# A change to a kernel

A Trainium2 kernel in raw Bass. Each change is traced through the code before it is run; then its result is given, and at the end why.

## The inputs

The reference program's inputs, by name, type and shape:

~~~text
x: float32 [8, 128, 128]
ctx_1024: float32 [8, 128, 128]
mask_Bx1xSxS2_if1: int32 [8, 1, 128, 128]
mask_BxSx1_ff1: float32 [8, 128, 1]
L0_xattn_Wv: float32 [128, 128]
L0_xattn_bv: float32 [128]
L0_xattn_Wk: float32 [128, 128]
L0_xattn_bk: float32 [128]
L0_xattn_Wq: float32 [128, 128]
L0_xattn_bq: float32 [128]
L0_xattn_Wo: float32 [128, 128]
L0_xattn_bo: float32 [128]
L0_xattn_rel_emb: float32 [128, 128]
L0_ffn_clip_x: float32 [1]
L0_ffn_clip_down: float32 [1]
L0_ffn_w_gate: float32 [352, 128]
L0_ffn_w_up: float32 [352, 128]
L0_ffn_w_down: float32 [128, 352]
L1_xattn_wq_w: float32 [128, 128]
L1_xattn_wq_b: float32 [128]
L1_xattn_wk_w: float32 [128, 128]
L1_xattn_wk_b: float32 [128]
L1_xattn_wv_w: float32 [128, 128]
L1_xattn_wv_b: float32 [128]
L1_xattn_wo_w: float32 [128, 128]
L1_xattn_wo_b: float32 [128]
L1_ffn_wqkv: float32 [2, 128, 1536]
L1_ffn_q_scale: float32 [2, 64]
L1_ffn_k_scale: float32 [2, 64]
L1_ffn_wo: float32 [2, 512, 128]
L1_ffn_ln_g: float32 [2, 128]
L1_ffn_ln_b: float32 [2, 128]
L1_ffn_w1: float32 [2, 128, 682]
L1_ffn_b1: float32 [2, 682]
L1_ffn_w2: float32 [2, 341, 128]
L1_ffn_b2: float32 [2, 128]
~~~

## The kernel

This version passes the check below. Parts that the changes do not touch are left out, as marked.

~~~python
from contextlib import ExitStack
import numpy as np
import concourse.bass as bass
from concourse import mybir
F32 = mybir.dt.float32
BF16 = mybir.dt.bfloat16
I32 = mybir.dt.int32
ALU = mybir.AluOpType
ACT = mybir.ActivationFunctionType
AX = mybir.AxisListType
P = 128
NB = 8
T = NB * P
H, D = 16, 8
G, HG = 2, 8
LH, LD = 8, 64
FT0 = (128, 128, 96)
I0 = sum(FT0)
FT1 = (128, 128, 85)
HID = sum(FT1)
QC = 8
NCH = P // QC
RING = 4
EPS = 1e-5
MASKED = -float(2 ** 66)
BANDED = -float(2 ** 100)
MAGIC = 12582912.0
QMAX = 127.0
SOFT = 1.0 / float(np.sqrt(np.float32(D)))
C_IDENT, C_SHIFT, C_BAND, C_ROWMASK, C_ROT, C_END = 0, 128, 256, 384, 392, 392 + 256
A_WQ, A_WK, A_WV, A_WO, A_BV, A_BO, A_BQK, A_REL, A_AM, A_END = 0, 256, 512, 640, 768, 896, 1024, 1028, 1028 + 512, 1548
Q_WG, Q_WU, Q_WD, Q_CLIP, Q_END = 0, 384, 768, 1120, 1122
F_QKV, F_WO, F_W1, F_W2, F_B1, F_B2, F_LN, F_SC, F_END = 0, 1536, 2048, 2730, 3114, 3120, 3248, 3250, 3250 + 128
def cross_attention_pack(wq, wk, wv, wo, bq, bk, bv, bo, rel=None, am=None):
    twice = lambda w: np.stack([w.reshape(P, G, 64)] * 2, 2).reshape(P, 256)
    col = lambda b: np.concatenate([b.reshape(G, 64).T] * 2, 0)
    row = lambda b: np.broadcast_to(b, (P, P))
    parts = [twice(wq), twice(wk), wv, wo, row(bv), row(bo), col(bq), col(bk)]
    if rel is not None:
        at = np.clip(np.clip(np.arange(256) - 127, -64, 64) + 64, 0, 127)
        ext = rel[at].T.reshape(G, 64, 256)
        parts += [np.concatenate([ext[g], ext[g]], 0) for g in range(G)] + [am]
    return np.ascontiguousarray(np.concatenate(parts, 1))
# ... lines 44 to 62 left out
def build(nc, x_d, ctxT_d, maskT_d, const_d, l0_d, ffn0_d, l1_d, f_d, out_d):
    with ExitStack() as stack:
        def sb(name, shape, dt=F32):
            return stack.enter_context(nc.sbuf_tensor(name, [P, *shape], dt))
        sems = {}
        def sem(name):
            if name not in sems:
                sems[name] = stack.enter_context(nc.semaphore(name))
            return sems[name]
        X = sb("X", [NB, P])
        Z = sb("Z", [NB, P])
        Y = sb("Y", [NB, P])
        ctxT = sb("ctxT", [T])
        YT = sb("YT", [T])
        const = sb("const", [C_END])
        w_x = sb("w_x", [A_END])
# ... lines 79 to 85 left out
        stA = sb("stA", [G, T], BF16)
        stB = sb("stB", [G, T], BF16)
        relA = sb("relA", [G, 256], BF16)
        relB = sb("relB", [G, 256], BF16)
# ... lines 90 to 92 left out
        RSIZE = RING * 3 * NB * QC * HG
        ring = blk16[:, 0:RSIZE].rearrange("p (r b n q h) -> p r b n q h", r=RING, b=3, n=NB, q=QC)
        part1 = blk16[:, RSIZE:RSIZE + 3 * T].rearrange("p (b t) -> p b t", b=3)
        full = sb("full", [2 * G, T])
        rest = sb("rest", [T])
        V = sb("V", [NB, H, D + 1])
        St = sb("St", [2, 512])
        PT = sb("PT", [HG * NB * P])
        mneg = sb("mneg", [2, 4], BF16)
        O = sb("O", [NB, P])
        OT = sb("OT", [NB, P])
        left_b = O[:, 0:4, :].rearrange("p n q -> p (n q)").bitcast(BF16)
# ... lines 105 to 113 left out
        w_x1 = w_f0[:, 0:A_REL]
# ... lines 115 to 140 left out
        def view(base, at, *shape):
            size = int(np.prod(shape))
            names = "abcd"[:len(shape)]
            v = base[:, at:at + size]
            return v if len(shape) == 1 else v.rearrange(f"p ({' '.join(names)}) -> p {' '.join(names)}",
                                                         **dict(zip(names, shape)))
        big = PT[:, :]
# ... lines 148 to 153 left out
        HG_ = view(big, 4096, 3, T)
# ... lines 155 to 157 left out
        R = view(blkf, 0, 2, T)
        SQ = view(blkf, 4096, T)
        T2 = view(blkf, 5120, T)
        QT = view(blkf, 6144, 2, 4, P)
        KT = view(blkf, 7168, 2, 4, P)
        VL = view(blkf, 9216, 3, LH, LD + 1)
        LO = view(blkf, 10776, 2, 512)
        LOT = full[:, 0, 0:512].rearrange("p (a b) -> p a b", a=4)
        hT = full[:, 1, :].rearrange("p (n t) -> p n t", n=NB)
        ps = stack.enter_context(nc.psum_tensor("ps", [P, 8, 512], F32))
        block = stack.enter_context(nc.Block())
        @block.sync
        def _(sp):
            sp.dma_start(X[:, :, :], x_d).then_inc(sem("x_in"), 16)
            sp.dma_start(const[:, :], const_d).then_inc(sem("const_in"), 16)
            sp.dma_start(ctxT[:, :], ctxT_d).then_inc(sem("ctx_in"), 16)
            sp.dma_start(w_x[:, :], l0_d).then_inc(sem("l0_in"), 16)
            sp.dma_start(maskT, maskT_d).then_inc(sem("mask_in"), 16)
            sp.dma_start(w_f0[:, :], ffn0_d).then_inc(sem("ffn0_in"), 16)
            sp.dma_start(w_f[:, 0, :], f_d[0]).then_inc(sem("f_in"), 16)
            sp.dma_start(w_f[:, 1, :], f_d[1]).then_inc(sem("f_in"), 16)
            sp.wait_ge(sem("wq"), 7)
            sp.dma_start(w_x1, l1_d).then_inc(sem("l1_in"), 16)
            sp.wait_ge(sem("result"), 1)
            sp.dma_start(out_d, Z[:, :, :]).then_inc(sem("stored"), 16)
            sp.wait_ge(sem("stored"), 16)
        @block.tensor
        def _(pe):
            mm, tr = nc.tensor.matmul, nc.tensor.transpose
            def add(out, l, r, start=False):
                return mm(out, l, r, start=start, stop=False, skip_group_check=True)
            def transpose_norm(k):
                for n in range(NB):
                    pe.wait_ge(sem("y"), NB * k + n + 1)
                    i = tr(ps[:, 6 + n // 4, (n % 4) * P:(n % 4 + 1) * P], Y[:, n, :], ident)
                    if n % 4 == 3:
                        i.then_inc(sem("yT_ps"), 1)
            def project(wx, w, src, g, which):
                for c in range(2):
                    i = mm(ps[:, 2 * which + c, :], wx[:, w + P * g:w + P * (g + 1)],
                           src[:, 512 * c:512 * (c + 1)], start=True, stop=True)
                i.then_inc(sem("proj_ps"), 1)
            def values(a):
                for n in range(NB):
                    i = mm(ps[:, 4 + n // 4, (n % 4) * P:(n % 4 + 1) * P], ctxT[:, P * n:P * (n + 1)],
                           (w_x, w_x1)[a][:, A_WV:A_WV + P], start=(n % 4 == 0), stop=True, skip_group_check=True)
                i.then_inc(sem("v_ps"), 1)
            def output_projection(a):
                for n in range(NB):
                    if n % 4 == 0:
                        pe.wait_ge(sem("o_norm"), 4 * a + 3 + n // 4)
                    i = tr(ps[:, n // 4, (n % 4) * P:(n % 4 + 1) * P], O[:, n, :], ident)
                    if n % 4 == 3:
                        i.then_inc(sem("oT_ps"), 1)
                for n in range(NB):
                    if n % 4 == 0:
                        pe.wait_ge(sem("oT"), 2 * a + n // 4 + 1)
                    i = mm(ps[:, 2 + n // 4, (n % 4) * P:(n % 4 + 1) * P], OT[:, n, :],
                           (w_x, w_x1)[a][:, A_WO:A_WO + P], start=(n % 4 == 0), stop=True, skip_group_check=True)
                    if n % 4 == 3:
                        i.then_inc(sem("wo_ps"), 1)
            pe.wait_ge(sem("ctx_in"), 16)
            pe.wait_ge(sem("l0_in"), 16)
            project(w_x, A_WK, ctxT, 0, 0)
            project(w_x, A_WK, ctxT, 1, 1)
            values(0)
            pe.wait_ge(sem("const_in"), 16)
            transpose_norm(0)
            pe.wait_ge(sem("yT"), 2)
            for g in range(G):
                pe.wait_ge(sem("proj"), g + 1)
                project(w_x, A_WQ, YT, g, g)
            def score_chunk(c):
                g, q = c // NCH, (c % NCH) * QC
                if c >= 4:
                    pe.wait_ge(sem("expd"), c - 3)
                pe.wait_ge(sem("ring"), c + 1)
                bank = ps[:, c % 4, :].rearrange("p (n q h) -> p n q h", q=QC, n=NB)
                add(bank, ident_b[:, :], pen_b[:, :, q:q + QC].rearrange("p n (q o) -> p n q o", o=1)
                    .to_broadcast([P, NB, QC, HG]), start=True)
                for n in range(NB):
                    for st, b in ((stA, 0), (stA, 1), (stB, 2)):
                        add(bank[:, n, :, :], st[:, g, P * n:P * (n + 1)], ring[:, c % RING, b, n, :, :])
                for i in range(QC):
                    off = 127 - (q + i)
                    for rl, b in ((relA, 0), (relA, 1), (relB, 2)):
                        last = add(bank[:, :, i, :], rl[:, g, off:off + P], ring[:, c % RING, b, :, i, :])
                last.then_inc(sem("scores"), 1)
            def turn_chunk(c):
                pe.wait_ge(sem("st_copied"), c + 1)
                if c >= 2:
                    pe.wait_ge(sem("chunk_max"), c - 1)
                for j in range(4):
                    i = tr(ps[:, 4 + c % 2, P * j:P * (j + 1)], St[:, c % 2, P * j:P * (j + 1)], ident)
                i.then_inc(sem("turned"), 1)
            def shift_chunk(c):
                pe.wait_ge(sem("chunk_max"), c + 1)
                for j in range(4):
                    i = add(ps[:, c % 4, P * j:P * (j + 1)],
                            mneg[:, c % 2, j:j + 1].to_broadcast([P, P]), negid_b[:, :])
                i.then_inc(sem("shifted"), 1)
            def weigh_values(w, n):
                g, q = w // 2, 64 * (w % 2)
                if n == 0:
                    pe.wait_ge(sem("expd"), NCH // 2 * (w + 1))
                if n % 4 == 0 and w == 2:
                    pe.wait_ge(sem("o_norm"), n // 4 + 1)
# ... lines 265 to 268 left out
                for h in range(HG):
                    i = mm(o[:, n % 4, h, :], pt[:, h, n, q:q + 64], V[:, n, HG * g + h, :],
                           start=(n % 4 == 0 and h == 0), stop=True, skip_group_check=True)
                if n % 4 == 3:
                    i.then_inc(sem("o_ps"), 1)
            pe.wait_ge(sem("consts_b"), 1)
            pe.wait_ge(sem("penalties"), 1)
            for c in range(G * NCH + NB + 2):
                if c < G * NCH:
                    score_chunk(c)
                if 1 <= c <= G * NCH:
                    turn_chunk(c - 1)
                if 2 <= c < G * NCH + 2:
                    shift_chunk(c - 2)
                if c >= NCH // 2 + 2:
                    weigh_values((c - 2) // NB - 1, (c - 2) % NB)
            output_projection(0)
            pe.wait_ge(sem("res_added"), 2)
            pe.wait_ge(sem("l1_in"), 16)
            for g in range(G):
                project(w_x1, A_WK, ctxT, g, g)
            pe.wait_ge(sem("proj"), 6)
            for m in range(2):
                for t, r in enumerate(FT0):
# ... lines 293 to 302 left out
            i.then_inc(sem("wqT_ps"), 1)
            mm(ps[:, 3, 0:P], wsc[:, 6:7].to_broadcast([P, P]), ident, start=True, stop=True).then_inc(sem("sdrow_ps"), 1)
            transpose_norm(1)
            def spread_max(k):
                pe.wait_ge(sem("pmax"), k + 1)
                tr(ps[0:1, 5, 0:P], pmax[:, k:k + 1], ident).then_inc(sem("pmaxT"), 1)
                pe.wait_ge(sem("gmax"), k + 1)
                mm(ps[:, 5, P:P + 1], ones[0:1, :], gmax[0:1, k:k + 1], start=True, stop=True).then_inc(sem("spread"), 1)
            spread_max(0)
            pe.wait_ge(sem("wqT"), 2)
# ... lines 313 to 338 left out
            def scores1(u):
                g, n = u // NB, u % NB
                if u == 0:
                    pe.wait_ge(sem("proj"), 8)
                if n == 0:
                    pe.wait_ge(sem("st_set"), 4 + g)
                if n % 4 == 0:
                    pe.wait_ge(sem("blocks"), 1 + 2 * g + n // 4)
# ... lines 347 to 353 left out
            def turn1(u):
                pe.wait_ge(sem("exp1"), u + 1)
                if u == 0:
                    pe.wait_ge(sem("v"), 2)
                for c in range(2):
                    if u >= 1:
                        pe.wait_ge(sem("pt1"), 2 * (u - 1) + c + 1)
                    for j in range(4):
                        i = tr(ps[:, 4 + c, P * j:P * (j + 1)], S1[:, u % 2, P * (4 * c + j):P * (4 * c + j + 1)], ident)
                    i.then_inc(sem("turned1"), 1)
# ... lines 364 to 376 left out
            U = G * NB
# ... lines 378 to 385 left out
            for l in range(2):
                W = w_f[:, l, :]
                for n in range(NB):
                    pe.wait_ge(sem("z"), n + 1 if l == 0 else 2 * NB + n // 4 + 1)
                    i = tr(ps[:, 6 + n // 4, (n % 4) * P:(n % 4 + 1) * P], Z[:, n, :], ident)
                    if n % 4 == 3:
# ... lines 392 to 396 left out
                def qkv(n):
                    pe.wait_ge(sem("zT"), 2 * l + n // 4 + 1)
                    if n >= 1:
                        pe.wait_ge(sem("qkv_read"), b + n)
                        pe.wait_ge(sem("rotated"), b + n)
                    for c in range(3):
                        i = mm(ps[:, c, :], hT[:, n, :], W[:, F_QKV + 512 * c:F_QKV + 512 * (c + 1)], start=True, stop=True)
                    i.then_inc(sem("qkv_ps"), 1)
                def turn_qk(n):
                    pe.wait_ge(sem("rope"), b + n + 1)
                    if n == 0:
                        pe.wait_ge(sem("zT"), 2 * l + 2)
                    elif n >= 2:
                        pe.wait_ge(sem("lo_norm"), b + n - 1)
                    else:
                        pe.wait_ge(sem("kT"), b + n)
                    for c in range(2):
                        for j in range(4):
                            i = tr(ps[:, 5 + c, P * j:P * (j + 1)], R[:, n % 2, P * (4 * c + j):P * (4 * c + j + 1)], ident)
                    i.then_inc(sem("qkT_ps"), 1)
                def score(n):
                    pe.wait_ge(sem("kT"), b + n + 1)
                    if n >= 1:
                        pe.wait_ge(sem("lexp"), b + n)
                    for c in range(2):
                        add(ps[:, 3 + c, :], ident_b[:, :],
                            band_b[:, :].rearrange("p (o k) -> p o k", o=1).to_broadcast([P, 4, P]), start=True)
                    for h in range(LH):
                        d, j = 64 * (h % 2), h // 2
                        i = add(ps[:, 3 + h % 2, P * j:P * (j + 1)], QT[d:d + 64, n % 2, j, :], KT[d:d + 64, n % 2, j, :])
                    i.then_inc(sem("lscores"), 1)
                def shift(n):
                    pe.wait_ge(sem("lmax"), b + n + 1)
                    for c in range(2):
                        i = add(ps[:, 3 + c, :], ident_b[:, :],
                                lneg[:, n % 2, 4 * c:4 * c + 4].rearrange("p (h o) -> p h o", o=1).to_broadcast([P, 4, P]))
                    i.then_inc(sem("lshifted"), 1)
                def turn_o(n):
                    pe.wait_ge(sem("lo_norm"), b + n + 1)
                    if n >= 1:
                        pe.wait_ge(sem("z"), zb + n)
                    for j in range(4):
                        i = tr(ps[:, 7, P * j:P * (j + 1)], LO[:, n % 2, P * j:P * (j + 1)], ident)
                    i.then_inc(sem("loT_ps"), 1)
                def project_o(n):
                    pe.wait_ge(sem("loT"), b + n + 1)
                    for j in range(4):
                        i = mm(ps[:, 7, 0:P], LOT[:, j, :], W[:, F_WO + P * j:F_WO + P * (j + 1)], start=(j == 0), stop=(j == 3))
                    i.then_inc(sem("lwo_ps"), 1)
                def turn_p(n):
                    pe.wait_ge(sem("lexp"), b + n + 1)
                    if n + 1 < NB:
                        pe.wait_ge(sem("kT"), b + n + 2)
                    for c in range(2):
                        for j in range(4):
                            i = tr(ps[:, 5 + c, P * j:P * (j + 1)], S1[:, n % 2, P * (4 * c + j):P * (4 * c + j + 1)], ident)
                        i.then_inc(sem("pT_ps"), 1)
                def weigh(n):
                    pe.wait_ge(sem("qkv_read"), b + n + 1)
                    for h in range(LH):
                        if h % 4 == 0:
                            pe.wait_ge(sem("p_turned"), 2 * (b + n) + h // 4 + 1)
                        s = 2 * (h % 4) + h // 4
                        i = mm(ps[:, 5 + h // 4, 65 * (h % 4):65 * (h % 4 + 1)], P1[:, n % 2, P * h:P * (h + 1)],
                               VL[:, n % 3, s, :], start=(h % 4 == 0), stop=True, skip_group_check=True)
                    i.then_inc(sem("lo_ps"), 1)
# ... lines 463 to 482 left out
                pe.wait_ge(sem("z"), zb + NB)
                mm(ps[:, 0, :].rearrange("p (n e) -> p n e", n=NB), const[:, C_SHIFT:C_SHIFT + P], Z[:, :, 64:128],
                   start=True, stop=True).then_inc(sem("shift_ps"), 1)
                transpose_norm(3 + l)
                pe.wait_ge(sem("yT"), 2 * (4 + l))
                for u in range(6):
# ... lines 489 to 491 left out
                    for m in range(2):
                        i = mm(ps[0:r, 1 + 2 * (u % 2) + m, :], W[:, F_W1 + HID * m + P * t:F_W1 + HID * m + P * t + r],
                               YT[:, 512 * c:512 * (c + 1)], start=True, stop=True)
                    i.then_inc(sem("w1_ps"), 1)
                for n in range(NB):
                    if n % 4 == 0:
                        pe.wait_ge(sem("ghid"), 6 * l + 3 * (n // 4) + 3)
                    for t, r in enumerate(FT1):
                        i = mm(ps[:, 5 if n < 4 else 0, (n % 4) * P:(n % 4 + 1) * P], HG_[0:r, t, P * n:P * (n + 1)],
                               W[0:r, F_W2 + P * t:F_W2 + P * (t + 1)], start=(n % 4 == 0 and t == 0), stop=(t == 2),
                               skip_group_check=True)
# ... lines 503 to 505 left out
        def _(dve):
            v = nc.vector
            done = [0]
            def step(i):
                i.then_inc(sem("dve_steps"), 1)
                done[0] += 1
            def settle():
                dve.wait_ge(sem("dve_steps"), done[0])
            def norm(k, src, dst, name):
                for n in range(NB):
                    step(v.bn_stats(stats[:, n, :], src[:, n, :]))
                settle()
                for n in range(NB):
                    step(v.bn_aggr(mv[:, n, :], stats[:, n, :]))
                settle()
                v.tensor_scalar(ve[:, :], mv[:, :, 1], EPS, None, ALU.add).then_inc(sem("ln_var"), 1)
                dve.wait_ge(sem("ln_var"), k + 1)
                dve.wait_ge(sem("ln_root"), k + 1)
                newton(ve[:, :], r0[:, :], nt, rstd[:, :])
                for n in range(NB):
                    v.tensor_scalar(dst[:, n, :], src[:, n, :], mv[:, n, 0:1], rstd[:, n:n + 1],
                                    ALU.subtract, ALU.mult).then_inc(sem(name), 1)
            def newton(x, r, tmp, out):
                step(v.tensor_tensor(tmp[:, 0, :], r, r, ALU.mult))
                settle()
                step(v.scalar_tensor_tensor(tmp[:, 1, :], tmp[:, 0, :], -0.5, x, ALU.mult, ALU.mult))
                settle()
                step(v.scalar_tensor_tensor(out, tmp[:, 1, :], 1.5, r, ALU.add, ALU.mult))
                settle()
            def split_stationary(f, A, B, C):
                one, left = left_b[:, 0:C], rest[:, 0:C]
                if C < T:
                    step(v.tensor_copy(A, f))
                    settle()
                step(v.tensor_tensor(left, f, A, ALU.subtract))
                settle()
                step(v.tensor_copy(one, left))
                settle()
                step(v.tensor_tensor(B, left, one, ALU.subtract))
                settle()
                step(v.tensor_copy(B[64:128], A[64:128]))
                settle()
                i = v.tensor_copy(A[64:128], one[64:128])
                return i
            def split_moving_step(f, g, k):
                p = (part, part1)[g][:, :, :]
                if k == 0:
                    step(v.tensor_copy(p[:, 0, :], f))
                elif k == 1:
                    step(v.tensor_tensor(rest[:, :], f, p[:, 0, :], ALU.subtract))
                elif k == 2:
                    step(v.tensor_copy(p[:, 1, :], rest[:, :]))
                elif k == 3:
                    step(v.tensor_tensor(p[:, 2, :], rest[:, :], p[:, 1, :], ALU.subtract))
                else:
                    step(v.tensor_copy(p[0:64, 2, :], p[0:64, 0, :]))
            def split_moving(f, g=0):
                for k in range(5):
                    split_moving_step(f, g, k)
                    settle()
            def set_ring(c):
                g, q = c // NCH, (c % NCH) * QC
                for b in range(3):
                    src = (part, part1)[g][:, b, :].rearrange("p (n t o) -> p n t o", n=NB, o=1)[:, :, q:q + QC, :]
                    keep = const[:, C_ROWMASK:C_ROWMASK + HG].rearrange("p (x y h) -> p x y h", x=1, y=1)
                    i = v.tensor_tensor(ring[:, c % RING, b, :, :, :], src.to_broadcast([P, NB, QC, HG]),
                                        keep.to_broadcast([P, NB, QC, HG]), ALU.mult)
                    if b < 2:
                        step(i)
                    else:
                        i.then_inc(sem("ring"), 1)
            def set_blocks(half, lo, hi):
                for k in range(lo, hi):
                    b, h = divmod(k, HG)
                    src = part[:, b, :].rearrange("p (n t) -> p n t", n=NB)
                    n, t = slice(4 * half, 4 * half + 4), slice(0, P)
                    i = v.tensor_scalar(blk[:, b, h, n, t], src[:, n, t],
                                        const[:, C_ROWMASK + h:C_ROWMASK + h + 1], None, ALU.mult)
                    if k < 3 * HG - 1:
                        step(i)
                    else:
                        i.then_inc(sem("blocks"), 1)
            def take_values(a):
                dve.wait_ge(sem("v_ps"), a + 1)
                for c in range(2):
                    i = v.tensor_tensor(V[:, 4 * c:4 * c + 4, :, 0:D],
                                        ps[:, 4 + c, :].rearrange("p (n h d) -> p n h d", n=4, h=H),
                                        (w_x, w_x1)[a][:, A_BV:A_BV + P].rearrange("p (o h d) -> p o h d", o=1, h=H)
                                        .to_broadcast([P, 4, H, D]), ALU.add)
                    if c == 0:
                        step(i)
                i.then_inc(sem("v"), 1)
            def divide(a, g, c):
                dve.wait_ge(sem("o_ps") if a == 0 else sem("weighed1"), 4 * g + 3 + c if a == 0 else 8 * g + 4 * c + 4)
                o = ps[:, 6 + c, 0:288].rearrange("p (n h d) -> p n h d", n=4, h=HG)
                r = rec[:, 4 * c:4 * c + 4, :]
                step(v.reciprocal(r, o[:, :, :, D]))
                settle()
                if a == 0:
                    step(v.tensor_tensor(r, r, w_x[:, A_AM + 4 * c:A_AM + 4 * c + 4].rearrange("p (n o) -> p n o", o=1)
                                         .to_broadcast([P, 4, HG]), ALU.mult))
                    settle()
                v.tensor_tensor(O[:, 4 * c:4 * c + 4, 64 * g:64 * (g + 1)].rearrange("p n (h d) -> p n h d", h=HG),
                                o[:, :, :, 0:D], r.rearrange("p n (h o) -> p n h o", o=1).to_broadcast([P, 4, HG, D]),
                                ALU.mult).then_inc(sem("o_norm"), 1)
            def add_projection(a):
                dve.wait_ge(sem("bias_added"), a + 1)
                for c in range(2):
                    dve.wait_ge(sem("wo_ps"), 2 * a + c + 1)
                    x = X[:, 4 * c:4 * c + 4, :]
                    v.tensor_tensor(x, ps[:, 2 + c, :].rearrange("p (n e) -> p n e", n=4), x, ALU.add)\
                        .then_inc(sem("res_added"), 1)
                dve.wait_ge(sem("res_added"), 4 * a + 2)
            def quantise(src, inv, tmp, out, name=None):
                step(v.tensor_scalar(tmp, src, inv, MAGIC, ALU.mult, ALU.add))
                settle()
                step(v.tensor_scalar(tmp, tmp, MAGIC - QMAX - 1.0, MAGIC + QMAX, ALU.max, ALU.min))
                settle()
                i = v.tensor_scalar(out, tmp, MAGIC, None, ALU.subtract)
                i.then_inc(sem(name), 1) if name else step(i)
            def quantise_weight(k):
                if k == 0:
                    dve.wait_ge(sem("ffn0_in"), 16)
                r = P if k == 6 else FT0[k % 3]
                src = w_f0[:, Q_WD:Q_WD + I0] if k == 6 else w_f0[0:r, Q_WG + P * k:Q_WG + P * (k + 1)]
                out = wd_i[:, :] if k == 6 else wq_i[0:r, k // 3, k % 3, :]
                tmp = wtmp[:, :] if k == 6 else wtmp[0:r, 0:P]
                sc, inv = wsc[0:r, k:k + 1], winv[0:r, k:k + 1]
                step(v.tensor_reduce(sc, src, AX.X, ALU.max, apply_absolute_value=True))
                settle()
                step(v.tensor_scalar(sc, sc, 1.0 / QMAX, None, ALU.mult))
                settle()
                step(v.reciprocal(inv, sc))
                settle()
                quantise(src, inv, tmp, out, "wq")
# ... lines 641 to 646 left out
            dve.wait_ge(sem("const_in"), 16)
            step(v.tensor_copy(ident_b[:, :], ident))
            step(v.tensor_scalar(negid_b[:, :], ident, -1.0, None, ALU.mult))
            v.tensor_copy(band_b[:, :], const[:, C_BAND:C_BAND + P]).then_inc(sem("consts_b"), 1)
            dve.wait_ge(sem("l0_in"), 16)
            split_stationary(w_x[:, A_REL:A_REL + 512], relA[:, :, :].rearrange("p g j -> p (g j)"),
                             relB[:, :, :].rearrange("p g j -> p (g j)"), 512).then_inc(sem("st_set"), 1)
            for g in range(G):
                dve.wait_ge(sem("proj"), g + 1)
                split_stationary(full[:, g, :], stA[:, g, :], stB[:, g, :], T).then_inc(sem("st_set"), 1)
            dve.wait_ge(sem("st_set"), 3)
            take_values(0)
            dve.wait_ge(sem("proj"), 3)
            split_moving(full[:, 2, :])
            for c in range(RING - 1):
                set_ring(c)
            for c in range(G * NCH):
                if c in (NCH + 8, NCH + 10):
                    divide(0, 0, (c - NCH - 8) // 2)
                dve.wait_ge(sem("turned"), c + 1)
                if c >= 2:
                    dve.wait_ge(sem("shifted"), c - 1)
                v.tensor_reduce(mneg[:, c % 2, :], ps[:, 4 + c % 2, :].rearrange("p (j k) -> p j k", j=4),
                                AX.X, ALU.max).then_inc(sem("chunk_max"), 1)
                if c + RING - 1 < G * NCH:
                    if c >= 1:
                        dve.wait_ge(sem("scores"), c)
                    if c + RING - 1 == NCH:
                        settle()
                    set_ring(c + RING - 1)
                if 6 <= c < 11:
                    if c == 6:
                        dve.wait_ge(sem("proj"), 4)
                    settle()
                    split_moving_step(full[:, 3, :], 1, c - 6)
                if 22 <= c < 29:
                    quantise_weight(c - 22)
            for c in range(2):
                divide(0, 1, c)
            add_projection(0)
            dve.wait_ge(sem("proj"), 5)
            split_moving(full[:, 0, :])
            norm(1, X, Y, "y")
            dve.wait_ge(sem("clip_exp"), 1)
            step(v.tensor_scalar(sig[:, :], clipe[:, :], 1.0, None, ALU.add))
            dve.wait_ge(sem("y"), 2 * NB)
            v.tensor_reduce(pmax[:, 0:1], Y[:, :, :], AX.XY, ALU.max, apply_absolute_value=True).then_inc(sem("pmax"), 1)
            settle()
            step(v.reciprocal(sig[:, :], sig[:, :]))
            def activation_scale(k):
                dve.wait_ge(sem("pmaxT"), k + 1)
                v.tensor_reduce(gmax[0:1, k:k + 1], ps[0:1, 5, 0:P], AX.X, ALU.max).then_inc(sem("gmax"), 1)
                dve.wait_ge(sem("spread"), k + 1)
                settle()
                step(v.tensor_scalar(asc[:, k:k + 1], ps[:, 5, P:P + 1], sig[:, k:k + 1], 1.0 / QMAX, ALU.mult, ALU.mult))
                settle()
                step(v.reciprocal(ainv[:, k:k + 1], asc[:, k:k + 1]))
                settle()
# ... lines 705 to 707 left out
            dve.wait_ge(sem("yT"), 4)
            quantise(YT[:, :], ainv[:, 0:1], qtmp[:, 0, :], xq, "xq")
            for u in range(6):
                c, t, r = u // 3, u % 3, FT0[u % 3]
# ... lines 712 to 716 left out
                step(v.tensor_reduce(hmax[0:r, u:u + 1], h, AX.X, ALU.max, apply_absolute_value=True))
            settle()
            v.tensor_reduce(pmax[:, 1:2], hmax[:, :], AX.X, ALU.max).then_inc(sem("pmax"), 1)
            activation_scale(1)
            for t, r in enumerate(FT0):
                quantise(HID0[0:r, t, :], ainv[0:r, 1:2], qtmp[0:r, t, :], hq[0:r, t, :], "hq" if t == 2 else None)
            settle()
            for c in range(2):
                dve.wait_ge(sem("down_ps"), c + 1)
                dve.wait_ge(sem("wqT"), 4)
                t = qtmp[:, 0, 512 * c:512 * (c + 1)].rearrange("p (n e) -> p n e", n=4)
                x = X[:, 4 * c:4 * c + 4, :]
                step(v.scalar_tensor_tensor(t, ps[:, 6 + c, :].rearrange("p (n e) -> p n e", n=4), asc[:, 1:2],
                                            sdrow[:, :].rearrange("p (o e) -> p o e", o=1).to_broadcast([P, 4, P]),
                                            ALU.mult, ALU.mult))
                settle()
                v.tensor_tensor(x, t, x, ALU.add).then_inc(sem("res_added"), 1)
            dve.wait_ge(sem("res_added"), 4)
            norm(2, X, Y, "y")
            set_blocks(0, 0, 24)
            dve.wait_ge(sem("proj"), 7)
            split_stationary(full[:, 2, :], stA[:, 0, :], stB[:, 0, :], T).then_inc(sem("st_set"), 1)
            take_values(1)
            for u in range(G * NB):
                s = ps[:, 2 * (u % 2):2 * (u % 2) + 2, :].rearrange("p b (h k) -> p (b h) k", k=P)
                dve.wait_ge(sem("scores1"), u + 1)
                step(v.tensor_reduce(m1[:, u % 2, :], s, AX.X, ALU.max))
                settle()
                if u >= 2:
                    dve.wait_ge(sem("turned1"), 2 * (u - 1))
                v.tensor_tensor(S1[:, u % 2, :].rearrange("p (h k) -> p h k", h=HG), s,
                                m1[:, u % 2, :].rearrange("p (h o) -> p h o", o=1).to_broadcast([P, HG, P]),
                                ALU.subtract).then_inc(sem("less_max"), 1)
                if u < 3:
                    set_blocks(1, 8 * u, 8 * u + 8)
                if u == 3:
                    dve.wait_ge(sem("blocks"), 2)
                    split_moving(full[:, 1, :])
                if 4 <= u < 7:
                    if u == 4:
                        dve.wait_ge(sem("scores1"), 4)
                    set_blocks(0, 8 * (u - 4), 8 * (u - 3))
                if u == 5:
                    dve.wait_ge(sem("proj"), 8)
                    split_stationary(full[:, 3, :], stA[:, 1, :], stB[:, 1, :], T).then_inc(sem("st_set"), 1)
                if 8 <= u < 11:
                    if u == 8:
                        dve.wait_ge(sem("scores1"), NB)
                    set_blocks(1, 8 * (u - 8), 8 * (u - 7))
                if u >= 6 and (u - 6) % 4 == 0:
                    divide(1, (u - 6) // 8, (u - 6) // 4 % 2)
# ... lines 768 to 770 left out
            for l in range(2):
                b, zb = NB * l, NB + 10 * l
                W = w_f[:, l, :]
# ... lines 774 to 795 left out
                def unit_norm(n):
                    dve.wait_ge(sem("root"), b + n + 1)
                    newton(ss[:, :], lr0[:, :], lnt, lr[:, :])
                    r = R[:, n % 2, :].rearrange("p (h j) -> p h j", j=LD)
                    v.tensor_tensor(r, r, lr[:, :].rearrange("p (h o) -> p h o", o=1).to_broadcast([P, 2 * LH, LD]),
                                    ALU.mult).then_inc(sem("rope"), 1)
# ... lines 802 to 805 left out
                def add_output(n):
                    dve.wait_ge(sem("lwo_ps"), b + n + 1)
                    v.tensor_tensor(Z[:, n, :], ps[:, 7, 0:P], Z[:, n, :], ALU.add).then_inc(sem("z"), 1)
                def divide_output(n):
                    dve.wait_ge(sem("lo_ps"), b + n + 1)
                    o = ps[:, 5:7, 0:260].rearrange("p b (h d) -> p b h d", h=4)
                    step(v.reciprocal(lrec[:, :].rearrange("p (b h) -> p b h", b=2), o[:, :, :, LD]))
                    settle()
                    if n >= 2:
                        dve.wait_ge(sem("loT_ps"), b + n - 1)
                    v.tensor_tensor(LO[:, n % 2, :].rearrange("p (h b d) -> p b h d", b=2, h=4), o[:, :, :, 0:LD],
                                    lrec[:, :].rearrange("p (b h o) -> p b h o", b=2, h=4).to_broadcast([P, 2, 4, LD]),
                                    ALU.mult).then_inc(sem("lo_norm"), 1)
# ... lines 819 to 843 left out
                for c in range(2):
                    dve.wait_ge(sem("w2_ps"), 2 * l + c + 1)
                    z = Z[:, 4 * c:4 * c + 4, :]
                    i = v.tensor_tensor(z, ps[:, 5 * (1 - c), :].rearrange("p (n e) -> p n e", n=4), z, ALU.add)
                    i.then_inc(sem("z") if l == 0 or c == 0 else sem("result"), 1)
        @block.scalar
        def _(act):
            a = nc.scalar.activation
            done = [0]
            def step(i):
                i.then_inc(sem("act_steps"), 1)
                done[0] += 1
            def settle():
                act.wait_ge(sem("act_steps"), done[0])
            def root(x, tmp, out, name):
                step(a(tmp, x, ACT.Ln))
                settle()
                a(out, tmp, ACT.Exp, scale=-0.5).then_inc(sem(name), 1)
            def norm_root(k):
                act.wait_ge(sem("ln_var"), k + 1)
                root(ve[:, :], lnv[:, :], r0[:, :], "ln_root")
            def take_projection(k, w, slot, bank, bias, first=None):
                act.wait_ge(sem("proj_ps"), k + 1)
                src = ps[:, bank:bank + 2, :].rearrange("p b c -> p (b c)")
                if first is not None:
                    step(a(first, src, ACT.Identity, bias=w[:, bias:bias + 1]))
                a(full[:, slot, :], src, ACT.Identity, bias=w[:, bias:bias + 1]).then_inc(sem("proj"), 1)
            def take_norm(k, scale=1.0, bias=0.0):
                for c in range(2):
                    act.wait_ge(sem("yT_ps"), 2 * k + c + 1)
                    a(YT[:, 512 * c:512 * (c + 1)], ps[:, 6 + c, :], ACT.Identity, bias=bias, scale=scale)\
                        .then_inc(sem("yT"), 1)
            def take_output(k):
                for c in range(2):
                    act.wait_ge(sem("oT_ps"), 2 * k + c + 1)
                    a(OT[:, 4 * c:4 * c + 4, :], ps[:, c, :].rearrange("p (n e) -> p n e", n=4), ACT.Copy)\
                        .then_inc(sem("oT"), 1)
            roots = "natural_log_exp_and_others"
            nc.scalar.preload_act_table_set(roots)
            norm_root(0)
            act.wait_ge(sem("l0_in"), 16)
            take_projection(0, w_x, 0, 0, A_BQK + 2, stA[:, 0, :])
            take_projection(1, w_x, 1, 2, A_BQK + 3, stA[:, 1, :])
            take_norm(0)
            take_projection(2, w_x, 2, 0, A_BQK)
            take_projection(3, w_x, 3, 2, A_BQK + 1)
            pt = PT[:, :].rearrange("p (h n q) -> p h n q", h=HG, n=NB)
            for i in range(G * NCH + 2):
                if i < G * NCH:
                    act.wait_ge(sem("scores"), i + 1)
                    if i >= 2:
                        act.wait_ge(sem("turned"), i - 1)
                    a(St[:, i % 2, :], ps[:, i % 4, :], ACT.Copy).then_inc(sem("st_copied"), 1)
                if i >= 2:
                    c, q = i - 2, (i - 2) % NCH * QC
                    act.wait_ge(sem("shifted"), c + 1)
                    if c >= NCH and c % (NCH // 2) == 0:
                        act.wait_ge(sem("o_ps"), 2 * (c // (NCH // 2)) - 2)
                    a(pt[:, :, :, q:q + QC], ps[:, c % 4, :].rearrange("p (n q h) -> p h n q", q=QC, n=NB),
                      ACT.Exp, scale=SOFT).then_inc(sem("expd"), 1)
            take_output(0)
            take_projection(4, w_x1, 0, 0, A_BQK + 2)
            take_projection(5, w_x1, 1, 2, A_BQK + 3)
            act.wait_ge(sem("ffn0_in"), 16)
            a(clipe[:, :], w_f0[:, Q_CLIP:Q_CLIP + 2], ACT.Exp, scale=-1.0).then_inc(sem("clip_exp"), 1)
            norm_root(1)
            for m in range(2):
                act.wait_ge(sem("wqT_ps"), m + 1)
                a(wqT[:, m, :], ps[:, m, 0:I0 // 2].bitcast(BF16), ACT.Copy).then_inc(sem("wqT"), 1)
            act.wait_ge(sem("wqT_ps"), 3)
            for t, r in enumerate(FT0):
                i = a(wdT[0:r, t, :], ps[0:r, 2, 64 * t:64 * (t + 1)].bitcast(BF16), ACT.Copy)
                i.then_inc(sem("wqT"), 1) if t == 2 else step(i)
            act.wait_ge(sem("sdrow_ps"), 1)
            a(sdrow[:, :], ps[:, 3, 0:P], ACT.Copy).then_inc(sem("wqT"), 1)
# ... lines 919 to 929 left out
            take_norm(2)
            take_projection(6, w_x1, 2, 0, A_BQK, stA[:, 0, :])
            take_projection(7, w_x1, 3, 2, A_BQK + 1, stA[:, 1, :])
            U = G * NB
            for u in range(U + 1):
# ... lines 935 to 946 left out
            for l in range(2):
                b, zb = NB * l, NB + 10 * l
                W = w_f[:, l, :]
# ... lines 950 to 956 left out
                def square(n):
                    act.wait_ge(sem("qkv_ps"), b + n + 1)
                    if b + n >= 1:
                        act.wait_ge(sem("ss"), b + n)
                    a(SQ, ps[:, 0:2, :].rearrange("p b c -> p (b c)"), ACT.Square).then_inc(sem("squared"), 1)
                def take_v(n):
                    if n >= 3:
                        act.wait_ge(sem("lo_ps"), b + n - 2)
                    a(VL[:, n % 3, :, 0:LD], ps[:, 2, :].rearrange("p (h d) -> p h d", h=LH), ACT.Copy)\
                        .then_inc(sem("qkv_read"), 1)
                def head_root(n):
                    act.wait_ge(sem("ss"), b + n + 1)
                    root(ss[:, :], lss[:, :], lr0[:, :], "root")
                def take_turned_o(n):
                    act.wait_ge(sem("loT_ps"), b + n + 1)
                    if b + n >= 1:
                        act.wait_ge(sem("lwo_ps"), b + n)
                    a(LOT, ps[:, 7, :].rearrange("p (j t) -> p j t", j=4), ACT.Copy).then_inc(sem("loT"), 1)
# ... lines 975 to 978 left out
                def take_turned_qk(n):
                    act.wait_ge(sem("qkT_ps"), b + n + 1)
                    if n >= 2:
                        act.wait_ge(sem("lscores"), b + n - 1)
                    step(a(QT[:, n % 2, :, :], ps[:, 5, :].rearrange("p (j t) -> p j t", j=4), ACT.Copy))
                    a(KT[:, n % 2, :, :], ps[:, 6, :].rearrange("p (j k) -> p j k", j=4), ACT.Copy).then_inc(sem("kT"), 1)
# ... lines 985 to 1024 left out
        def _(pool):
            g_ = nc.gpsimd
            row = lambda t: t.rearrange("p (o e) -> p o e", o=1).to_broadcast([P, NB, P])
            def add_bias(k, w, y):
                pool.wait_ge(sem("y"), y)
                g_.tensor_tensor(X[:, :, :], X[:, :, :], row(w[:, A_BO:A_BO + P]), ALU.add).then_inc(sem("bias_added"), 1)
# ... lines 1031 to 1038 left out
            for l in range(2):
                sc = w_f[:, l, F_SC:F_SC + P].rearrange("p (s j) -> p s j", s=2)
                g_.tensor_tensor(tabs[:, l, 0, :, :], rot[:, 0], sc, ALU.mult).then_inc(sem("pool_steps"), 1)
                for k in (0, 32):
                    i = g_.tensor_tensor(tabs[:, l, 1, :, k:k + 32], rot[:, 1, :, k:k + 32], sc[:, :, 32 - k:64 - k], ALU.mult)
                    i.then_inc(sem("tables") if l == 1 and k == 32 else sem("pool_steps"), 1)
            pool.wait_ge(sem("l1_in"), 16)
            add_bias(1, w_x1, 3 * NB)
# ... lines 1047 to 1059 left out
def kernel(**inputs):
# ... lines 1061 to 1086 left out
    args = [nc.dram_tensor(f"{k}_dram", a.shape, mybir.dt.from_np(a.dtype), kind="ExternalInput").ap()
            for k, a in arrays.items()]
    out = nc.dram_tensor("out_dram", (P, NB, P), F32, kind="ExternalOutput").ap()
# ... lines 1090 to 1093 left out
~~~

## The check

Each version is built for the chip and then run in the instruction-level simulator with its race detector on. The run must end, and the outputs must be finite and agree with the reference within bounds. A version can fail by a data race, a semaphore race, a deadlock, NaN or inf, wrong values, a read of memory that it has not written, or a refusal by the build. The simulator fills memory that was never written with NaN and refuses most reads of bytes that still belong to an earlier tile.

## Change 1, to the kernel above

~~~diff
--- before.py
+++ after.py
@@ -199,7 +199,7 @@
                 i.then_inc(sem("proj_ps"), 1)
             def values(a):
                 for n in range(NB):
-                    i = mm(ps[:, 4 + n // 4, (n % 4) * P:(n % 4 + 1) * P], ctxT[:, P * n:P * (n + 1)],
+                    i = mm(ps[:, (6, 4)[a] + n // 4, (n % 4) * P:(n % 4 + 1) * P], ctxT[:, P * n:P * (n + 1)],
                            (w_x, w_x1)[a][:, A_WV:A_WV + P], start=(n % 4 == 0), stop=True, skip_group_check=True)
                 i.then_inc(sem("v_ps"), 1)
             def output_projection(a):
@@ -219,18 +219,24 @@
             pe.wait_ge(sem("ctx_in"), 16)
             pe.wait_ge(sem("l0_in"), 16)
             project(w_x, A_WK, ctxT, 0, 0)
-            project(w_x, A_WK, ctxT, 1, 1)
-            values(0)
             pe.wait_ge(sem("const_in"), 16)
             transpose_norm(0)
             pe.wait_ge(sem("yT"), 2)
-            for g in range(G):
-                pe.wait_ge(sem("proj"), g + 1)
-                project(w_x, A_WQ, YT, g, g)
+            project(w_x, A_WQ, YT, 0, 1)
+            project(w_x, A_WK, ctxT, 1, 2)
+            pe.wait_ge(sem("proj"), 2)
+            project(w_x, A_WQ, YT, 1, 1)
+            values(0)
             def score_chunk(c):
                 g, q = c // NCH, (c % NCH) * QC
                 if c >= 4:
                     pe.wait_ge(sem("expd"), c - 3)
+                if c == 0:
+                    pe.wait_ge(sem("st_set"), 2)
+                elif c == 2:
+                    pe.wait_ge(sem("proj"), 4)
+                elif c == NCH:
+                    pe.wait_ge(sem("st_set"), 3)
                 pe.wait_ge(sem("ring"), c + 1)
                 bank = ps[:, c % 4, :].rearrange("p (n q h) -> p n q h", q=QC, n=NB)
                 add(bank, ident_b[:, :], pen_b[:, :, q:q + QC].rearrange("p n (q o) -> p n q o", o=1)
@@ -245,6 +251,8 @@
                 last.then_inc(sem("scores"), 1)
             def turn_chunk(c):
                 pe.wait_ge(sem("st_copied"), c + 1)
+                if c == 0:
+                    pe.wait_ge(sem("proj"), 3)
                 if c >= 2:
                     pe.wait_ge(sem("chunk_max"), c - 1)
                 for j in range(4):
@@ -532,21 +540,26 @@
                 settle()
                 step(v.scalar_tensor_tensor(out, tmp[:, 1, :], 1.5, r, ALU.add, ALU.mult))
                 settle()
+            def split_stationary_step(f, A, B, C, k):
+                one, left = left_b[:, 0:C], rest[:, 0:C]
+                if k == 0:
+                    step(v.tensor_tensor(left, f, A, ALU.subtract))
+                elif k == 1:
+                    step(v.tensor_copy(one, left))
+                elif k == 2:
+                    step(v.tensor_tensor(B, left, one, ALU.subtract))
+                elif k == 3:
+                    step(v.tensor_copy(B[64:128], A[64:128]))
+                else:
+                    v.tensor_copy(A[64:128], one[64:128]).then_inc(sem("st_set"), 1)
             def split_stationary(f, A, B, C):
-                one, left = left_b[:, 0:C], rest[:, 0:C]
                 if C < T:
                     step(v.tensor_copy(A, f))
                     settle()
-                step(v.tensor_tensor(left, f, A, ALU.subtract))
-                settle()
-                step(v.tensor_copy(one, left))
-                settle()
-                step(v.tensor_tensor(B, left, one, ALU.subtract))
-                settle()
-                step(v.tensor_copy(B[64:128], A[64:128]))
-                settle()
-                i = v.tensor_copy(A[64:128], one[64:128])
-                return i
+                for k in range(5):
+                    split_stationary_step(f, A, B, C, k)
+                    if k < 4:
+                        settle()
             def split_moving_step(f, g, k):
                 p = (part, part1)[g][:, :, :]
                 if k == 0:
@@ -589,7 +602,7 @@
                 dve.wait_ge(sem("v_ps"), a + 1)
                 for c in range(2):
                     i = v.tensor_tensor(V[:, 4 * c:4 * c + 4, :, 0:D],
-                                        ps[:, 4 + c, :].rearrange("p (n h d) -> p n h d", n=4, h=H),
+                                        ps[:, (6, 4)[a] + c, :].rearrange("p (n h d) -> p n h d", n=4, h=H),
                                         (w_x, w_x1)[a][:, A_BV:A_BV + P].rearrange("p (o h d) -> p o h d", o=1, h=H)
                                         .to_broadcast([P, 4, H, D]), ALU.add)
                     if c == 0:
@@ -650,13 +663,12 @@
             v.tensor_copy(band_b[:, :], const[:, C_BAND:C_BAND + P]).then_inc(sem("consts_b"), 1)
             dve.wait_ge(sem("l0_in"), 16)
             split_stationary(w_x[:, A_REL:A_REL + 512], relA[:, :, :].rearrange("p g j -> p (g j)"),
-                             relB[:, :, :].rearrange("p g j -> p (g j)"), 512).then_inc(sem("st_set"), 1)
-            for g in range(G):
-                dve.wait_ge(sem("proj"), g + 1)
-                split_stationary(full[:, g, :], stA[:, g, :], stB[:, g, :], T).then_inc(sem("st_set"), 1)
-            dve.wait_ge(sem("st_set"), 3)
-            take_values(0)
-            dve.wait_ge(sem("proj"), 3)
+                             relB[:, :, :].rearrange("p g j -> p (g j)"), 512)
+            dve.wait_ge(sem("proj"), 1)
+            dve.wait_ge(sem("st_set"), 1)
+            split_stationary(full[:, 0, :], stA[:, 0, :], stB[:, 0, :], T)
+            dve.wait_ge(sem("proj"), 2)
+            dve.wait_ge(sem("st_set"), 2)
             split_moving(full[:, 2, :])
             for c in range(RING - 1):
                 set_ring(c)
@@ -674,18 +686,21 @@
                     if c + RING - 1 == NCH:
                         settle()
                     set_ring(c + RING - 1)
-                if 6 <= c < 11:
-                    if c == 6:
+                if c == 2:
+                    take_values(0)
+                if 3 <= c < 8:
+                    if c == 3:
                         dve.wait_ge(sem("proj"), 4)
                     settle()
-                    split_moving_step(full[:, 3, :], 1, c - 6)
+                    split_moving_step(full[:, 3, :], 1, c - 3)
+                if 8 <= c < 13:
+                    settle()
+                    split_stationary_step(full[:, 1, :], stA[:, 1, :], stB[:, 1, :], T, c - 8)
                 if 22 <= c < 29:
                     quantise_weight(c - 22)
             for c in range(2):
                 divide(0, 1, c)
             add_projection(0)
-            dve.wait_ge(sem("proj"), 5)
-            split_moving(full[:, 0, :])
             norm(1, X, Y, "y")
             dve.wait_ge(sem("clip_exp"), 1)
             step(v.tensor_scalar(sig[:, :], clipe[:, :], 1.0, None, ALU.add))
@@ -720,6 +735,8 @@
             activation_scale(1)
             for t, r in enumerate(FT0):
                 quantise(HID0[0:r, t, :], ainv[0:r, 1:2], qtmp[0:r, t, :], hq[0:r, t, :], "hq" if t == 2 else None)
+            dve.wait_ge(sem("proj"), 5)
+            split_moving(full[:, 0, :])
             settle()
             for c in range(2):
                 dve.wait_ge(sem("down_ps"), c + 1)
@@ -735,7 +752,7 @@
             norm(2, X, Y, "y")
             set_blocks(0, 0, 24)
             dve.wait_ge(sem("proj"), 7)
-            split_stationary(full[:, 2, :], stA[:, 0, :], stB[:, 0, :], T).then_inc(sem("st_set"), 1)
+            split_stationary(full[:, 2, :], stA[:, 0, :], stB[:, 0, :], T)
             take_values(1)
             for u in range(G * NB):
                 s = ps[:, 2 * (u % 2):2 * (u % 2) + 2, :].rearrange("p b (h k) -> p (b h) k", k=P)
@@ -758,7 +775,7 @@
                     set_blocks(0, 8 * (u - 4), 8 * (u - 3))
                 if u == 5:
                     dve.wait_ge(sem("proj"), 8)
-                    split_stationary(full[:, 3, :], stA[:, 1, :], stB[:, 1, :], T).then_inc(sem("st_set"), 1)
+                    split_stationary(full[:, 3, :], stA[:, 1, :], stB[:, 1, :], T)
                 if 8 <= u < 11:
                     if u == 8:
                         dve.wait_ge(sem("scores1"), NB)
@@ -883,9 +900,9 @@
             norm_root(0)
             act.wait_ge(sem("l0_in"), 16)
             take_projection(0, w_x, 0, 0, A_BQK + 2, stA[:, 0, :])
-            take_projection(1, w_x, 1, 2, A_BQK + 3, stA[:, 1, :])
             take_norm(0)
-            take_projection(2, w_x, 2, 0, A_BQK)
+            take_projection(1, w_x, 2, 2, A_BQK)
+            take_projection(2, w_x, 1, 4, A_BQK + 3, stA[:, 1, :])
             take_projection(3, w_x, 3, 2, A_BQK + 1)
             pt = PT[:, :].rearrange("p (h n q) -> p h n q", h=HG, n=NB)
             for i in range(G * NCH + 2):
@@ -902,11 +919,11 @@
                     a(pt[:, :, :, q:q + QC], ps[:, c % 4, :].rearrange("p (n q h) -> p h n q", q=QC, n=NB),
                       ACT.Exp, scale=SOFT).then_inc(sem("expd"), 1)
             take_output(0)
-            take_projection(4, w_x1, 0, 0, A_BQK + 2)
-            take_projection(5, w_x1, 1, 2, A_BQK + 3)
             act.wait_ge(sem("ffn0_in"), 16)
             a(clipe[:, :], w_f0[:, Q_CLIP:Q_CLIP + 2], ACT.Exp, scale=-1.0).then_inc(sem("clip_exp"), 1)
             norm_root(1)
+            take_projection(4, w_x1, 0, 0, A_BQK + 2)
+            take_projection(5, w_x1, 1, 2, A_BQK + 3)
             for m in range(2):
                 act.wait_ge(sem("wqT_ps"), m + 1)
                 a(wqT[:, m, :], ps[:, m, 0:I0 // 2].bitcast(BF16), ACT.Copy).then_inc(sem("wqT"), 1)
~~~

### Trace

1. Hunks, in order.
 - `values`: banks become `(6, 4)[a] + n // 4`, so 6 and 7 for a=0, and 4 and 5 for a=1.
 - PE prologue: new order K0 (banks 0,1), transposes (6,7), Q0 (2,3), K1 (4,5), wait `proj` 2, Q1 (2,3), values (6,7).
 - `score_chunk`: new waits `st_set` 2 at c=0, `proj` 4 at c=2, `st_set` 3 at c=16.
 - `turn_chunk`: new wait `proj` 3 at c=0.
 - `split_stationary` is cut into five steps; the last one increments `st_set` itself.
 - `take_values`: reads banks 6,7 for a=0.
 - DVE prologue: splits rel and K0 only, then Q0; the K1 split and the values are gone from there.
 - DVE loop: values at c=2, Q1 split at c=3..7, K1 split at c=8..12.
 - `split_moving(full[:, 0, :])` moves from before `norm(1, ...)` to after the `hq` quantise; two outer `then_inc` on `st_set` are removed.
 - ACT: `take_projection` order, slots and banks; projections 4 and 5 move after `norm_root(1)`.

2. Pairing of projections. PE `proj_ps`: 1 = K0 in 0,1; 2 = Q0 in 2,3; 3 = K1 in 4,5; 4 = Q1 in 2,3. ACT: (0, slot 0, bank 0, +2, stA 0), (1, slot 2, bank 2, +0), (2, slot 1, bank 4, +3, stA 1), (3, slot 3, bank 2, +1). The pack puts `col(bq)` first and `col(bk)` second, so +0,+1 are Q and +2,+3 are K. Slots 0,1 hold K and 2,3 hold Q as before. `proj` counts are K0, Q0, K1, Q1.

3. Does Q1 overwrite Q0 in banks 2,3 while ACT still reads them? `pe.wait_ge(sem("proj"), 2)` comes before it, and increment 2 is on ACT's read of Q0. The same count shows that banks 0,1 were read, since ACT is a strict FIFO and increment 1 belongs to K0. K0's bf16 write into `stA` reads the same banks ahead of the `full` write on the same queue.

4. Values in banks 6,7. The transposes of Y were there; PE waited `yT` 2, both ACT reads. The first matmul of each bank has `start=(n % 4 == 0)`, and the columns do not overlap. DVE reads after `v_ps` 1. The next printed writer of 6,7 is `weigh_values`, first at PE trip c=10. That trip runs `score_chunk(10)`, which waits `ring` 11. DVE's `take_values(0)` sits at c=2, after `set_ring(5)` (`ring` 6); `ring` 7 comes at c=3, behind it on a strict FIFO. So both the read of banks 6,7 and the write of V come before. Part of `weigh_values` is left out, but the ring wait in `score_chunk` is printed.

5. Score banks. c=0 and c=1 use banks 0,1, cleared by step 3. c=2 and c=3 use 2,3, where ACT may still read Q1: `elif c == 2: pe.wait_ge(sem("proj"), 4)` closes both. Chunk 4 returns to bank 0 behind `expd` 1. `turn_chunk(0)` writes bank 4, where K1 was: `proj` 3 covers the read. `turn_chunk(1)` writes bank 5, later on the same queue.

6. Stationary operands for group 0. Chunk 0 reads relA, relB, stA 0 and stB 0. `st_set` 2 is the K0 split's last copy; rel was 1. Inside `split_stationary`, a settle follows each of k=0..3, and k=4 carries the increment. In k=3, `B[64:128]` reads `A[64:128]` before k=4 overwrites it, with a settle between. For rel, `C < T` still makes the initial bf16 copy.

7. Scratch reuse in the prologue. rel's k=4 reads `one`, and K0's k=1 writes `one`. `dve.wait_ge(sem("st_set"), 1)` stands between. After K0, `st_set` 2 is awaited before Q0's split writes `rest`. `proj` 2 guards `full[:, 2, :]`, which is now Q0's slot at count 2.

8. Loop, c=3..7. At c=3 DVE waits `proj` 4, so slot 3 and also slot 1 with stA 1 are written. Steps k=0..4 each have a settle before them. `rest` is written at c=4 and last read at c=6 (k=3, counted in `dve_steps`, settled at c=7). `part1` is finished at c=7. `set_ring(16)` runs at c=13 and needs it; the settles of c=8..12 already covered it. `part1` and the ring are disjoint slices of `blk16`.

9. Loop, c=8..12. c=8: `rest` = full 1 − stA 1. c=9: `one`. c=10: stB 1. c=11: upper half of stB. c=12: upper half of stA, `st_set` 3. A settle comes before each, so every producer has completed. Does `left_b`, which lies in O, meet `divide(0, 0, 0)`? That runs at c=24, after `turned` 25. PE reached that through `score_chunk(16)`, which had waited `st_set` 3, so the c=12 read of `one` is done.

10. Could the `st_set` 3 wait deadlock? DVE trip 12 needs `turned` 13, issued in PE trip 13, before trip 16. DVE trip 12 also waits `scores` 12, issued in PE trip 11. `set_ring(14)`, needed by PE trip 14, runs at DVE c=11 after `turned` 12, issued in PE trip 12. No cycle. At c=2 and c=3, `v_ps` and `proj_ps` 4 were issued by PE before the chunk loop, and ACT takes projection 3 before its own loop.

11. Prologue deadlock. PE's second projection now needs `yT` 2, hence Y from DVE's norm 0. Nothing printed after `const_in` runs norm 0, while the old code also needed YT for `proj` 3, which DVE awaited before its loop; so norm 0 lies in the left-out lines ahead. ACT: `norm_root(0)`, K0, `take_norm(0)`, Q0, matching PE's order.

12. Counts of `st_set` in the second attention. The increments moved into k==4: two from layer 1's calls give 4 and 5. `scores1` (partly left out) waits `4 + g`. No caller applies `.then_inc` to the now absent return value: the rel call and the two layer 1 calls were all changed.

13. ACT after the loop. `norm_root(1)` waits `ln_var` 2, from DVE's `norm(1, X, Y, "y")`. Did DVE need `proj` 5 first? That wait was moved away. DVE gets there through `wo_ps` and `bias_added`. ACT then takes projections 4 and 5, and PE passes `proj` 6. PE's transposes of Y follow that, and DVE waits for `pmaxT` only later. No cycle. The bias in `w_x1` is covered because PE waits `l1_in` before raising `proj_ps` 5.

14. Moved `split_moving`. It reads `full[:, 0, :]` after `proj` 5, and writes `part` and `rest`. `part` was already live through this FFN in the old order, so its later write meets no FFN tenant. `rest` and slot 0 of `full` are now used in mid-FFN; the view constants are left out, and among printed views `LOT` lies in slot 0, much later. `set_blocks(0, 0, 24)` comes after the new place and its settles.

15. Forecast. Each bank handover has a wait on its reader. The riskiest new access is the K1 split spread over c=8..12, read by PE at chunk 16; `elif c == NCH: pe.wait_ge(sem("st_set"), 3)` closes it, and the values' move to banks 6,7 is closed by `yT` 2 and the ring wait. What remains is a possible alias of `rest` or `full[:, 0]` in unseen lines, for which no printed line speaks. The version is expected to pass.

Verdict before the run: it passes the check (chance of passing: 86 in 100).

### Result

The version passed the check. It also gave the right result on a Trainium2 chip.

## Why change 1 passed

A near version failed with a data race:

~~~text
PsumBankConflict: PSUM bank conflict (core 0): PE WRITE(ps) and the earlier Activation READ(ps) both use PSUM bank 0, partitions 0-31, and nothing orders them: the earlier instruction is Activation instruction #8 and engine PE is only synchronized with Activation instructions through #7.
Prior Instruction I-5562 : ACT Activation wait:S[proj_ps]>=3 out=[dt.float32@full_set+3072:[[4096, 128], [1, 1024]]] in=[dt.float32@ps_set:[[4096, 128], [1, 1024]], dt.float32@w_x_set+1025:[[1548, 128], [1, 1]], 1, 0] func=ActivationFunctionType.Identity  update:S[proj]++1
[cut]
~~~

From that version to this one (the hunks that bear on the fault; 3 others are left out):

~~~diff
--- before.py
+++ after.py
@@ -224,9 +224,8 @@
             pe.wait_ge(sem("yT"), 2)
             project(w_x, A_WQ, YT, 0, 1)
+            project(w_x, A_WK, ctxT, 1, 2)
+            pe.wait_ge(sem("proj"), 2)
+            project(w_x, A_WQ, YT, 1, 1)
             values(0)
-            pe.wait_ge(sem("proj"), 1)
-            project(w_x, A_WQ, YT, 1, 0)
-            pe.wait_ge(sem("proj"), 2)
-            project(w_x, A_WK, ctxT, 1, 1)
             def score_chunk(c):
                 g, q = c // NCH, (c % NCH) * QC
@@ -235,4 +234,6 @@
                 if c == 0:
                     pe.wait_ge(sem("st_set"), 2)
+                elif c == 2:
+                    pe.wait_ge(sem("proj"), 4)
                 elif c == NCH:
                     pe.wait_ge(sem("st_set"), 3)
@@ -251,4 +252,6 @@
             def turn_chunk(c):
                 pe.wait_ge(sem("st_copied"), c + 1)
+                if c == 0:
+                    pe.wait_ge(sem("proj"), 3)
                 if c >= 2:
                     pe.wait_ge(sem("chunk_max"), c - 1)
@@ -902,6 +903,6 @@
             take_norm(0)
             take_projection(1, w_x, 2, 2, A_BQK)
-            take_projection(2, w_x, 3, 0, A_BQK + 1)
-            take_projection(3, w_x, 1, 2, A_BQK + 3, stA[:, 1, :])
+            take_projection(2, w_x, 1, 4, A_BQK + 3, stA[:, 1, :])
+            take_projection(3, w_x, 3, 2, A_BQK + 1)
             pt = PT[:, :].rearrange("p (h n q) -> p h n q", h=HG, n=NB)
             for i in range(G * NCH + 2):
~~~

The change reuses PSUM banks before the chunk loop, so the likeliest break was a score chunk opening a bank that ACT was still reading.

In the near version Q1 went to banks 0 and 1 (`project(w_x, A_WQ, YT, 1, 0)`), and ACT took it with `take_projection(2, w_x, 3, 0, A_BQK + 1)`. Before chunk 0, PE waited `proj` 2, `st_set` 2 and `ring` 1. DVE had waited only `proj` 2 by then, so none of these covered the third projection.

The message fits: an ACT read of bank 0 after `proj_ps` 3, written to `full_set+3072`, which is slot 3. PE was synchronised only through ACT instruction #7, and the read is #8. The PE write is not named; it is likely chunk 0's opening `add(..., start=True)`.

Here banks 0 and 1 hold only K0 before chunk 0, and `pe.wait_ge(sem("proj"), 2)` covers that read. Q1 sits in banks 2 and 3 behind `proj` 4 at chunk 2. K1 sits in bank 4 behind `proj` 3 at `turn_chunk(0)`; bank 5 follows on the same queue.

The rule comes from the message and from the Trainium skill's PSUM page: two engines on one bank and quadrant must be ordered, whatever the addresses.

The trace in hindsight. The forecast was right. Step 5 decided it, with step 3: chunks 0 and 1 use banks 0 and 1, which here hold only K0, and step 3 shows that `proj` 2 covers ACT's read of them; in the near version they held Q1.

Step 9 is false in "after `turned` 25": `divide(0, 0, 0)` stands before that wait in trip 24, so DVE has waited only `turned` 24, and then waits `o_ps` 3. PE trip 24 is still past chunk 16, so the finding holds.

Step 1 is false in "two outer `then_inc` on `st_set` are removed": the diff removes four.

Steps 11 and 14 rest on left-out lines (norm 0, the views), and step 4 on partly printed `weigh_values`. The pass settles the simulator's side of the doubt about `rest` and slot 0 of `full`; the chip's correct result was reported separately.

To carry over. When projections are reordered or moved between PSUM banks before a loop that reuses those banks, find for each bank the last reader on another engine and check that the first new writer waits, directly or through another engine, on that reader's count or a later compute increment of its engine, not on an earlier one.
